# A change to a kernel

A Trainium2 kernel in raw Bass. Each change is traced through the code before it is run; then its result is given, and at the end why.

## The inputs

From the reference program:

~~~python
kernel_name = 'mk_flamingo_gated_d2_seqx_r8_71bb53'
~~~

The reference program's inputs, by name, type and shape:

~~~text
x: float32 [16, 64, 512]
ctx_1024: float32 [16, 64, 128]
_lenS2: int32 [16]
mask_SxS2_ff0: float32 [64, 64]
g_xattn: float32 [2]
g_ffn: float32 [2]
L0_xattn_L_sy: float32 [64, 64]
L0_xattn_L_gy_w: float32 [64, 128]
L0_xattn_L_gy_b: float32 [64]
L0_xattn_L_yy_w: float32 [512, 64]
L0_xattn_L_yy_b: float32 [512]
L0_xattn_L_ys: float32 [256, 512]
L0_xattn_L_ss: float32 [256, 64]
L0_xattn_L_gs_w: float32 [256, 128]
L0_xattn_L_gs_b: float32 [256]
L0_xattn_Wa_s: float32 [64, 64]
L0_xattn_Wa_h: float32 [64, 128]
L0_xattn_ba: float32 [64]
L0_xattn_conv_w: float32 [10, 1, 101]
L0_xattn_Wa_f: float32 [64, 10]
L0_xattn_va: float32 [64]
L0_ffn_gate_w: float32 [16, 512]
L0_ffn_bias: float32 [16]
L0_ffn_Wg: float32 [16, 256, 512]
L0_ffn_Wu: float32 [16, 256, 512]
L0_ffn_Wd: float32 [16, 512, 256]
L0_ffn_Sg: float32 [256, 512]
L0_ffn_Su: float32 [256, 512]
L0_ffn_Sd: float32 [512, 256]
L1_ffn_gate_w: float32 [16, 512]
L1_ffn_w_gate_up: float32 [16, 256, 512]
L1_ffn_w_down: float32 [16, 512, 128]
L1_ffn_shared_w_gate_up: float32 [1024, 512]
L1_ffn_shared_w_down: float32 [512, 512]
~~~

## The kernel

This version passes the check below. Parts that the changes do not touch are left out, as marked.

~~~python
from contextlib import ExitStack
import numpy as np
import concourse.bass as bass
from concourse import mybir
ALU = mybir.AluOpType
ACT = mybir.ActivationFunctionType
AX = mybir.AxisListType
F32 = mybir.dt.float32
F16 = mybir.dt.float16
BF16 = mybir.dt.bfloat16
I32 = mybir.dt.int32
U32 = mybir.dt.uint32
P = 128
B, L, H = 16, 64, 512
T, D, HS = 64, 128, 64
A, FCH, KW = 64, 10, 101
NTOK = B * L
NT = NTOK // P
HC = H // P
PAD = 13
KWP = KW + 2 * PAD
NU = T // 2
GROUPS = [(0, 12), (12, 18), (18, 32)]
CHUNKS = [(0, 6), (6, 12), (12, 18), (18, 25), (25, 32)]
E = 16
G, R, HD = 8, 4, 16
EPS = 1e-5
PSCALE = 1024.0
class Moe:
    def __init__(self, tag, inter, top, shared):
        self.tag, self.I, self.K, self.shared = tag, inter, top, shared
        self.IC = inter // P
        self.NB = NTOK * top // P + E - 1
        assert self.NB % 4 == 3
class Turn:
    def __init__(self, j, c):
        self.j, self.c = j, c
        self.par, self.slot = c % 2, c % 4
        self.n = 4 * j + c
        self.h = 2 * j + c // 2
        self.q = j + c // 4
    def next(self, d=1):
        return Turn(self.j, self.c + d)
MOES = [Moe("f0", 256, 4, 1), Moe("f1", 128, 2, 2)]
NEG = -1e30
# ... lines 46 to 68 left out
def build(nc, a, out, stage):
    _, where = constants()
    with ExitStack() as ctx:
        def sb(name, shape, dt=F32):
            return ctx.enter_context(nc.sbuf_tensor(name, shape, dt))
        def ps(name, shape=(P, 512)):
            return ctx.enter_context(nc.psum_tensor(name, list(shape), F32))
        def sem(name):
            return ctx.enter_context(nc.semaphore(name))
        bank = [ps(f"bank{i}") for i in range(8)]
        const = sb("const", [P, sum(n for _, n in where.values())])
        def cn(name, rows=P):
            at, n = where[name]
            return const[0:rows, at:at + n]
        ident = cn("ident")
        xres = sb("xres", [P, NT, H])
# ... lines 85 to 90 left out
        gates_g = sb("gates_g", [P, 4])
        ctxT = sb("ctxT", [D, T, B])
        ctxP = sb("ctxP", [P, 8, D])
        lens_i = sb("lens_i", [B, 1], I32)
        lens_f = sb("lens_f", [B, 1])
        maskb = sb("maskb", [B, T])
        lys = sb("lys", [P, HC, 4 * HS])
        lss = sb("lss", [HS, 4 * HS])
        lgs = sb("lgs", [D, 4 * HS])
        gsb = sb("gsb", [HS, 4])
        wasT = sb("wasT", [HS, 2, A])
        wahT = sb("wahT", [D, A])
        bacol = sb("bacol", [P, 1])
        convp = sb("convp", [FCH, KWP])
        wafT = sb("wafT", [FCH, A])
        va2 = sb("va2", [P, 2])
        lgyT = sb("lgyT", [D, HS])
        lsyT = sb("lsyT", [HS, HS])
        gyb = sb("gyb", [HS, 1])
        yyT = sb("yyT", [HS + 1, H])
        comb = sb("comb", [P, A])
        region = sb("region", [P, 3 * 4096])
        tr_f = region[:, 4096:8192]
        toep_w = region[:, 0:4096]
        toepA = toep_w[:, 0:2048].bitcast(BF16)
        toepB = toep_w[:, 2048:4096].bitcast(BF16)
        ctx3 = sb("ctx3", [P, 3, 8 * D], BF16)
        ctxr = sb("ctxr", [P, 8 * D])
        comb_d = nc.dram_tensor("comb_d", [P + T, A], F32).ap()
        enc = sb("enc", [P, NU * B])
        pre = region[0:HS, 8192:12288].rearrange("p (l g b) -> p l g b", l=L, g=4)
        ghist = sb("ghist", [D, L, B])
        shist = sb("shist", [HS, L + 1, B])
# ... lines 124 to 153 left out
        NYG = 8
        yrow = [hidT[:, i // 2, (i % 2) * H:(i % 2 + 1) * H] for i in range(NYG)]
        NBM = MOES[0].NB
        KM = MOES[0].K
# ... lines 158 to 192 left out
        hd = [nc.dram_tensor(f"hid_d{m}", [NTOK, H], F32).ap() for m in range(2)]
        yd = [nc.dram_tensor(f"y_d{m}", [mo.NB * P, H], F32).ap() for m, mo in enumerate(MOES)]
        amask = sb("amask", [P, T])
        ctxD = sb("ctxD", [P, B, D])
        qb = [sb(f"qb{i}", [P, R * L]) for i in range(2)]
# ... lines 198 to 201 left out
        ap_ = [encloc, pact]
        aT = [x[:, :].rearrange("p (c t) -> p c t", c=4) for x in (enc, th)]
        arec = [sb(f"arec{i}", [P, P]) for i in range(2)]
        attT = region[:, 8192:12288].rearrange("p (r t) -> p r t", r=R)
        def loc(u0, u1):
            n = max(n for n in range(3) if u0 >= GROUPS[n][0])
            return bank[(0, 1, 7)[n]][:, (u0 - GROUPS[n][0]) * B:(u1 - GROUPS[n][0]) * B]
        SW, RO, EB, AT, GT, RG = bank[4][:, 256:256 + B], bank[2], bank[3], bank[4], bank[5], bank[6]
        def gate(g):
            return RO[0:HS, 0:B] if g == 3 else RG[0:HS, g * B:(g + 1) * B]
        names = """x_in w_in dchain achain  rstd_rdy hid_rdy tr_rdy tr_used pre_mm pre_used toep_mm comb_rdy comb_st toep_in toep_hi toep_rest ctx_hi ctx_rest
        enc_mm enc_used w_ready init_rdy loc_rdy sw_rdy pact_rdy th_rdy al_rdy eb_rdy nmax_rdy p_rdy r_rdy at_rdy ae_rdy
        alT_rdy gt_rdy gT_rdy rg_rdy tg_rdy c2_rdy tc_rdy s_rdy prebuf_rdy ghist_rdy shist_rdy pb_free
        yg_mm yg_rdy y_mm x1_rdy out_done stat_rdy
        qkv_rdy as_mm  smx_rdy am_rdy aexp_rdy at_mm aT_rdy ao_mm ao_used attb_mm att_x""".split()
        for mo in MOES:
            names += [f"{mo.tag}_{n}" for n in """hid_st logit_mm  act_done exp_in route_oh pos_mm  hot_rdy hot_mm
            list_rdy eb_rdy w_in0 w_in1 w_in2 w_in3 xg_in0 xg_in1 xt_mm xt_rdy h_mm th_rdy  z_rdy zt_mm zt_rdy o_mm ob_rdy ob_st0 ob_st1
            sw_in sh_mm sh_th sh_z sh_zt sh_ztr sh_o sh_x yg_in0 yg_in1 yg_in2 yg_in3 yg_in4 yg_in5 yg_in6 yg_in7 yg_used""".split()]
        s = {n: sem(n) for n in names}
        block = ctx.enter_context(nc.Block())
        WLOADS = [(const[:, :], a["const"]), (ctxT[:, :, :], a["ctxT"]), (ctxP[:, :, :], a["ctxP"]), (lens_i[:, :], a["lens"]),
                  (lys[:, :, :], a["lysT"]), (lss[:, :], a["lssT"]), (lgs[:, :], a["lgsT"]), (gsb[:, :], a["gsb"]),
                  (wasT[:, 0, :], a["wasT"]), (wasT[:, 1, :], a["wasT"]), (wahT[:, :], a["wahT"]), (bacol[0:A, :], a["ba"]),
                  (bacol[A:P, :], a["ba"]), (wafT[:, :], a["wafT"]),
                  (lgyT[:, :], a["lgyT"]), (lsyT[:, :], a["lsyT"]), (gyb[:, :], a["gyb"]), (yyT[:, :], a["yyT"]),
                  (gates_g[:, :], a["gg"]), (gw[:, :, :, :], a["gw"]), (bias0[:, :], a["bias0"]),
                  (amask[0:T, :], a["amask"]), (amask[T:P, :], a["amask"]),
                  (ctxD[0:T, :, :], a["ctxD"]), (ctxD[T:P, :, :], a["ctxD"])]
        NW = len(WLOADS) + 3
        @block.sync
        def _(sp):
            for i in range(NT):
                sp.dma_start(xres[:, i, :], a["x"][i * P:(i + 1) * P, :]).then_inc(s["x_in"], 16)
            for dst, src in WLOADS:
                sp.dma_start(dst, src).then_inc(s["w_in"], 16)
            sp.wait_ge(s["init_rdy"], 1)
            sp.dma_start(convp[:, PAD:PAD + KW], a["convw"]).then_inc(s["w_in"], 16)
            sp.dma_start(va2[0:A, 1:2], a["va"]).then_inc(s["w_in"], 16)
            sp.dma_start(va2[A:P, 0:1], a["va"]).then_inc(s["w_in"], 16)
            sp.wait_ge(s["comb_rdy"], 1)
            sp.dma_start(comb_d[0:KWP, :], comb[0:KWP, :]).then_inc(s["comb_st"], 16)
            sp.wait_ge(s["comb_st"], 16)
            windows = bass.AP(comb_d.tensor, 0, [[A, T], [1, T * A]])
            for half in range(2):
                sp.dma_start(tr_f[half * T:(half + 1) * T, :], windows).then_inc(s["toep_in"], 16)
            def mixture(m):
                mo = MOES[m]
                q = lambda n: s[f"{mo.tag}_{n}"]
                for h in range(mo.shared):
                    if m == 0:
                        sp.wait_ge(s["yg_mm"], 1)
                    else:
                        sp.wait_ge(s["f0_o_mm"], 4 + MOES[0].NB)
                    sp.dma_start(wbuf1[h][:, :, :], a[f"s1_{m}"][h]).then_inc(q("sw_in"), 16)
                    sp.dma_start(wbuf2[h][:, :, :], a[f"s2_{m}"][h]).then_inc(q("sw_in"), 16)
                for i in range(NT):
                    sp.wait_ge(s["hid_rdy"], (2 * m + 1) * NT + i + 1)
                    sp.dma_start(hd[m][i * P:(i + 1) * P, :], hid[:, i, :]).then_inc(q("hid_st"), 16)
                sp.wait_ge(q("eb_rdy"), 1)
                sp.wait_ge(q("sh_o"), NT * mo.shared)
                def weights(b):
                    sp.wait_ge(q("o_mm"), b.n + 1)
                    e = sp.value_load(ebi[0:1, bass.ds(b.n, 1)], min_val=0, max_val=E - 1)
                    sp.dma_start(wbuf1[b.slot][:, :, 0:2 * mo.I], a[f"w1_{m}"][bass.ds(e, 1)].rearrange("x p c n -> (x p) c n")).then_inc(q(f"w_in{b.slot}"), 16)
                    sp.dma_start(wbuf2[b.slot][:, 0:mo.IC, :], a[f"w2_{m}"][bass.ds(e, 1)].rearrange("x p c n -> (x p) c n")).then_inc(q(f"w_in{b.slot}"), 16)
                def store(b):
                    sp.wait_ge(q("ob_rdy"), b.n + 2)
                    sp.dma_start(yd[m][bass.ds(b.n * P, P), :], ob[b.par][:, :]).then_inc(q(f"ob_st{b.par}"), 16)
                def step(b, more=True):
                    if more:
                        weights(b.next(3))
                    store(b)
                for c_ in range(3):
                    weights(Turn(0, c_))
                step(Turn(0, 0))
                with sp.Fori(0, (mo.NB - 7) // 4) as j:
                    for c_ in range(1, 5):
                        step(Turn(j, c_))
                for n in range(mo.NB - 6, mo.NB):
                    step(Turn(0, n), more=n + 3 < mo.NB)
            mixture(0)
            mixture(1)
            for i in range(NT):
                sp.wait_ge(s["f1_yg_used"], MOES[1].K * (i + 1))
                sp.dma_start(out[i * P:(i + 1) * P, :], xres[:, i, :]).then_inc(s["out_done"], 16)
            sp.wait_ge(s["out_done"], 16 * NT)
        @block.vector
        def _(v):
            ch = [0]
            def link(ins):
                ch[0] += 1
                ins.then_inc(s["dchain"], 1)
                v.wait_ge(s["dchain"], ch[0])
            v.memset(convp[:, :], 0.0)
            link(v.memset(va2[:, :], 0.0))
# ... lines 298 to 301 left out
            link(v.memset(yg[HS:HS + 1, :], 1.0))
            v.memset(prebuf[:, 0, 0:1], 0.0).then_inc(s["init_rdy"], 1)
            v.memset(ae[:, :, :], 0.0).then_inc(s["alT_rdy"], 1)
            v.memset(prebuf[:, 1, 0:1], 0.0).then_inc(s["s_rdy"], 1)
            def layernorm_stats():
                for i in range(NT):
                    ins = v.bn_stats(stats[:, i, :], xres[:, i, :])
                link(ins)
                for i in range(NT):
                    ins = v.bn_aggr(mv[:, i, :], stats[:, i, :])
                link(ins)
                v.tensor_scalar(vareps[:, :], mv[:, :, 1], EPS, None, ALU.add).then_inc(s["stat_rdy"], 1)
            def layernorm_apply(n):
                v.wait_ge(s["rstd_rdy"], n)
                if n >= 3:
                    v.wait_ge(s["f0_hid_st"], 16 * NT)
                for i in range(NT):
                    src, dst = xres[:, i, :], hid[:, i, :]
                    if n == 3:
                        src = src.rearrange("p (g r d) -> p g r d", g=G, r=R)
                        dst = dst.rearrange("p (r g d) -> p g r d", g=G, r=R)
                    v.tensor_scalar(dst, src, mv[:, i, 0:1], rstd[:, i:i + 1], ALU.subtract,
                                    ALU.mult).then_inc(s["hid_rdy"], 1)
            def transposed(n):
                for i in range(NT):
                    v.wait_ge(s["tr_rdy"], (n - 1) * NT + i + 1)
                    src = bank[i % 2][:, :].rearrange("p (c t) -> p c t", c=HC)
                    if n == 3:
                        dst = hidT[:, :, :].rearrange("p c t -> p (c t)").rearrange(
                            "p (b c l) -> p c l b", b=B, c=HC)[:, :, i * 8:(i + 1) * 8, :]
                        for c in range(HC):
                            ins = v.tensor_copy(dst[:, c], src[:, c].rearrange("p (l b) -> p l b", b=B))
                        ins.then_inc(s["tr_used"], 1)
                    else:
                        v.tensor_copy(hidT[:, :, i * P:(i + 1) * P], src).then_inc(s["tr_used"], 1)
            v.wait_ge(s["x_in"], 16 * NT)
            layernorm_stats()
            layernorm_apply(1)
            transposed(1)
            v.wait_ge(s["w_in"], 16 * NW)
            v.tensor_scalar(wasT[:, :, :], wasT[:, :, :], 0.5, None, ALU.mult)
            v.tensor_scalar(lsyT[:, :], lsyT[:, :], 0.5, None, ALU.mult)
            v.tensor_scalar(lgs[:, 2 * HS:3 * HS], lgs[:, 2 * HS:3 * HS], 2.0, None, ALU.mult)
            v.tensor_copy(lens_f[:, :], lens_i[:, :])
            for g in (0, 1, 3):
                v.tensor_scalar(lss[:, g * HS:(g + 1) * HS], lss[:, g * HS:(g + 1) * HS], 0.5, None, ALU.mult)
            link(v.memset(nmax[:, :], 0.0))
            v.tensor_scalar(maskb[:, :], cn("tcount", B), lens_f[:, 0:1], NEG, ALU.is_ge, ALU.mult).then_inc(s["w_ready"], 1)
            for n in range(8):
                g, hf = n // 2, n % 2
                v.wait_ge(s["pre_mm"], n + 1)
                v.tensor_scalar(pre[:, hf * 32:(hf + 1) * 32, g, :],
                                bank[n % 2][0:HS, :].rearrange("p (l b) -> p l b", b=B), gsb[:, g:g + 1],
                                2.0 if g == 2 else 1.0, ALU.add, ALU.mult).then_inc(s["pre_used"], 1)
            v.wait_ge(s["enc_mm"], 1)
            v.tensor_scalar(enc[:, :], bank[2][:, :], bacol[:, 0:1], None, ALU.add).then_inc(s["enc_used"], 1)
            v.wait_ge(s["toep_mm"], 1)
            v.tensor_scalar(comb[0:KWP, :], bank[3][0:KWP, 0:A], 1.0 / PSCALE, None, ALU.mult).then_inc(s["comb_rdy"], 1)
            cflat = ctxP[:, :, :].rearrange("p j d -> p (j d)")
            v.tensor_scalar(cflat, cflat, 1.0 / PSCALE, None, ALU.mult).then_inc(s["ctx_rest"], 1)
            v.wait_ge(s["ctx_hi"], 1)
            v.tensor_tensor(ctxr[:, :], cflat, ctx3[:, 0, :], ALU.subtract).then_inc(s["ctx_rest"], 1)
            v.wait_ge(s["ctx_hi"], 2)
            v.tensor_tensor(ctx3[:, 2, :], ctxr[:, :], ctx3[:, 1, :], ALU.subtract).then_inc(s["ctx_rest"], 1)
            v.wait_ge(s["toep_hi"], 1)
            v.tensor_tensor(tr_f[T:P, :], tr_f[T:P, :], toepA[T:P, :], ALU.subtract).then_inc(s["toep_rest"], 1)
            v.wait_ge(s["toep_hi"], 2)
            v.tensor_tensor(toepB[T:P, :], tr_f[T:P, :], toepA[T:P, :], ALU.subtract).then_inc(s["toep_rest"], 1)
            def encoder_location(n):
                u0, u1 = GROUPS[n]
                return v.tensor_tensor(encloc[:, u0 * B:u1 * B], enc[:, u0 * B:u1 * B], loc(u0, u1), ALU.add)
            v.wait_ge(s["loc_rdy"], 2)
            link(encoder_location(0))
            link(encoder_location(1))
            base = ch[0]
            UB = GROUPS[2][0]
            PER = 5
            with v.Fori(0, L) as l:
                k = [0]
                def clink(ins):
                    k[0] += 1
                    ins.then_inc(s["dchain"], 1)
                    v.wait_ge(s["dchain"], base + l * PER + k[0])
                v.wait_ge(s["sw_rdy"], l + 1)
                for n, (u0, u1) in enumerate(CHUNKS):
                    if u0 == UB:
                        v.wait_ge(s["loc_rdy"], 3 * l + 3)
                        clink(encoder_location(2))
                    sl = slice(u0 * B, u1 * B)
                    v.tensor_tensor(pact[:, sl].rearrange("p (u b) -> p u b", b=B),
                                    encloc[:, sl].rearrange("p (u b) -> p u b", b=B),
                                    SW.unsqueeze(1).broadcast_to([P, u1 - u0, B]), ALU.add).then_inc(s["pact_rdy"], 1)
                v.wait_ge(s["eb_rdy"], l + 1)
                v.tensor_reduce(nmax[:, :], EB[0:B, 0:T], AX.X, ALU.max, negate=True).then_inc(s["nmax_rdy"], 1)
                v.wait_ge(s["p_rdy"], l + 1)
                clink(v.reciprocal(rinv[:, :], psum_e[:, :]))
                v.tensor_scalar(pn[0:B, :].rearrange("p (r t) -> p r t", r=2), prob[:, :].unsqueeze(1).broadcast_to([B, 2, T]),
                                rinv[:, 0:1], PSCALE, ALU.mult, ALU.mult).then_inc(s["r_rdy"], 1)
                v.wait_ge(s["at_rdy"], l + 1)
                v.tensor_copy(al2[:, 0, :], AT[:, 0:B]).then_inc(s["al_rdy"], 1)
                halves = [(slice(h * T, (h + 1) * T), slice(h * 8, (h + 1) * 8)) for h in range(2)]
                for r_, b_ in halves:
                    v.tensor_copy(ae[r_, 0, b_], AT[r_, b_])
# ... lines 405 to 407 left out
                ins.then_inc(s["ae_rdy"], 1)
                v.tensor_tensor(al2[:, 1, :], AT[:, 0:B], al2[:, 0, :], ALU.subtract).then_inc(s["al_rdy"], 1)
                v.wait_ge(s["gt_rdy"], l + 1)
                v.wait_ge(s["ghist_rdy"], l + 1)
# ... lines 412 to 434 left out
            def route(m):
                mo = MOES[m]
                K, NB, NK = mo.K, mo.NB, NT * mo.K
# ... lines 438 to 444 left out
                else:
# ... lines 446 to 448 left out
                    v.tensor_tensor(sc2[:, :, :], lg, smax[:, :].unsqueeze(2).broadcast_to([P, NT, E]),
                                    ALU.subtract).then_inc(q("exp_in"), 1)
                    v.wait_ge(q("act_done"), 1)
                    link(v.tensor_reduce(wsum[:, :], sc[:, :, :], AX.X, ALU.add))
# ... lines 453 to 488 left out
                link(v.tensor_reduce(ebf[:, 0:NB], ecmp[:, 0:NB, :], AX.X, ALU.add))
                v.tensor_scalar(ebi[:, 0:NB], ebf[:, 0:NB], float(E - 1), None, ALU.min).then_inc(q("eb_rdy"), 1)
                link(v.scalar_tensor_tensor(place[:, :, :], bstart[:, :].unsqueeze(1).broadcast_to([P, NT, E]), float(P),
                                            cum[:, :, :], ALU.mult, ALU.add))
# ... lines 493 to 515 left out
            def shared(m):
                mo = MOES[m]
                q = lambda n: s[f"{mo.tag}_{n}"]
                N = NT * mo.shared
                def inner(n):
                    p_ = n % 2
                    hb = bank[p_]
                    v.wait_ge(q("sh_th"), n + 1)
                    link(v.scalar_tensor_tensor(ga[p_][:, :], gth[p_][:, :], 1.0, hb[:, 0:256], ALU.add, ALU.mult))
                    v.tensor_tensor(zb[p_][:, :], ga[p_][:, :], hb[:, 256:512], ALU.mult).then_inc(q("sh_z"), 1)
                def outer(n):
                    p_ = n % 2
                    v.wait_ge(q("sh_zt"), n + 1)
                    v.tensor_copy(zT[p_][:, :, :], bank[2][:, 0:256].rearrange("p (c t) -> p c t", c=2)).then_inc(q("sh_ztr"), 1)
                    v.wait_ge(q("sh_o"), n + 1)
                    i = n % NT
                    if n >= NT:
                        v.wait_ge(q("sh_x"), n - NT + 1)
                    v.scalar_tensor_tensor(xres[:, i, :], bank[3 + p_][:, :], halfg[:, 2 + m:3 + m], xres[:, i, :],
                                           ALU.mult, ALU.add).then_inc(q("sh_x"), 1)
# ... lines 536 to 540 left out
            def experts(m):
                mo = MOES[m]
                I, IC = mo.I, mo.IC
                q = lambda n: s[f"{mo.tag}_{n}"]
                base = ch[0]
                def inner(b):
                    v.wait_ge(q("th_rdy"), b.n + 1)
                    v.scalar_tensor_tensor(ga[b.par][:, 0:I], gth[b.par][:, 0:I], 1.0, bank[2 + b.par][:, 0:I], ALU.add,
                                           ALU.mult).then_inc(s["dchain"], 1)
                    v.wait_ge(s["dchain"], base + 1 + b.n)
                    v.tensor_tensor(zb[b.par][:, 0:I], ga[b.par][:, 0:I], bank[2 + b.par][:, I:2 * I], ALU.mult).then_inc(q("z_rdy"), 1)
                def outer(b):
                    v.wait_ge(q("zt_mm"), b.n + 1)
                    v.tensor_copy(zT[b.par][:, 0:IC, :], bank[4][:, 0:I].rearrange("p (c t) -> p c t", c=IC)).then_inc(q("zt_rdy"), 1)
                def step(b, first=False):
                    if not first:
                        outer(b.next(-1))
                    inner(b)
# ... lines 559 to 579 left out
            def attention():
                base = ch[0]
                def scores(n, par):
                    v.wait_ge(s["as_mm"], n + 1)
                    v.wait_ge(s["aexp_rdy"], n + 1)
                    sb_ = bank[par][:, :].rearrange("p (g t) -> p g t", g=G)
                    v.tensor_tensor(sm[par][:, :, :], sb_, amask[:, :].unsqueeze(1).broadcast_to([P, G, T]),
                                    ALU.add).then_inc(s["smx_rdy"], 1)
                    v.wait_ge(s["smx_rdy"], n + 1)
                    v.tensor_reduce(amax[par][:, :], sm[par][:, :, :], AX.X, ALU.max).then_inc(s["dchain"], 1)
                    v.wait_ge(s["dchain"], base + 1 + n)
                    v.tensor_tensor(sm[par][:, :, :], sm[par][:, :, :], amax[par][:, :].unsqueeze(2).broadcast_to([P, G, T]),
                                    ALU.subtract).then_inc(s["am_rdy"], 1)
                def norm(n, par, b, rp):
                    v.wait_ge(s["ao_mm"], n + 5)
                    v.reciprocal(arec[par][:, :], bank[4 + par][:, P:2 * P]).then_inc(s["ao_used"], 1)
                    v.wait_ge(s["ao_used"], 2 * n + 5)
                    dst = attT[:, :, :].rearrange("p r (l b) -> p b r l", b=B)[:, bass.ds(b, 1), 2 * rp:2 * rp + 2, :]
                    v.tensor_tensor(dst, bank[4 + par][:, 0:P].rearrange("p (x r l) -> p x r l", x=1, r=2),
                                    arec[par][:, :].rearrange("p (x r l) -> p x r l", x=1, r=2), ALU.mult).then_inc(s["ao_used"], 1)
                def step(n, q_, b, first=False, last=False):
                    if not last:
                        scores(n, q_ % 2)
                    if not first:
                        norm(n - 2, q_ % 2, b - 1, q_ % 2)
                N = 2 * B
                v.sem_inc(s["ao_used"], 4)
                for n in range(2):
                    step(n, n, 0, first=True)
                with v.Fori(0, (N - 4) // 4) as j:
                    for q_ in range(4):
                        step(4 * j + 2 + q_, q_, 2 * j + 1 + q_ // 2)
                for n in range(N - 2, N + 2):
                    step(n, n, n // 2, last=n >= N)
                ch[0] += N
                for i in range(NT):
# ... lines 616 to 636 left out
            route(1)
            shared(1)
            experts(1)
            combine(1)
        @block.gpsimd
        def _(g):
            def rstds(n):
                g.wait_ge(s["stat_rdy"], n)
                g.tensor_tensor(rstd[:, :], vareps[:, :], cn("half")[:, 0:NT], ALU.pow).then_inc(s["rstd_rdy"], 1)
            g.wait_ge(s["w_in"], 16 * NW)
            rstds(1)
            g.wait_ge(s["pre_used"], 8)
            g.wait_ge(s["init_rdy"], 1)
            g.memset(shist[:, 0, :], 0.0).then_inc(s["shist_rdy"], 1)
            g.memset(ghist[:, 0, :], 0.0).then_inc(s["ghist_rdy"], 1)
            g.wait_ge(s["pb_free"], 1)
            g.tensor_copy(prebuf[:, :, :], pre[:, 0, :, :]).then_inc(s["prebuf_rdy"], 1)
            def keep(l):
                g.wait_ge(s["gT_rdy"], l + 1)
                g.tensor_copy(ghist[:, l, :], gT[:, :]).then_inc(s["ghist_rdy"], 1)
                g.wait_ge(s["s_rdy"], l + 2)
                g.tensor_copy(shist[:, l + 1, :], s2[:, :]).then_inc(s["shist_rdy"], 1)
            with g.Fori(0, L - 1) as l:
                g.wait_ge(s["pb_free"], l + 2)
                g.tensor_copy(prebuf[:, :, :], pre[:, l + 1, :, :]).then_inc(s["prebuf_rdy"], 1)
                keep(l)
            keep(L - 1)
            def gathers(m):
                mo = MOES[m]
                q = lambda n: s[f"{mo.tag}_{n}"]
                g.wait_ge(q("list_rdy"), 1)
                g.wait_ge(q("hid_st"), 16 * NT)
                for b in range(mo.NB):
                    g.wait_ge(q("xt_mm"), b + 1)
                    g.indirect_dma_start(out=xg[b % 2][:, :], out_offset=None, in_=hd[m],
                                         in_offset=bass.IndirectOffsetOnAxis(ap=tli[:, b:b + 1], axis=0)).then_inc(q(f"xg_in{b % 2}"), 16)
                for par in range(2):
                    g.wait_ge(q(f"ob_st{par}"), 16 * (mo.NB // 2 + 2 - par))
                for n in range(NT * mo.K):
                    if n >= NYG:
                        g.wait_ge(q("yg_used"), n - NYG + 1)
                    g.indirect_dma_start(out=yrow[n % NYG][:, :], out_offset=None, in_=yd[m],
                                         in_offset=bass.IndirectOffsetOnAxis(ap=sloti[:, n:n + 1], axis=0)).then_inc(q(f"yg_in{n % NYG}"), 16)
            def attention_operands():
                g.wait_ge(s["tr_used"], 3 * NT)
                qT = hidT[:, :, :].rearrange("p c t -> p (c t)").rearrange("p (b x) -> p b x", b=B)
                def batch(b, par):
                    g.wait_ge(s["ao_mm"], 2 * b + 2)
                    g.tensor_copy(qb[par][:, :], qT[:, bass.ds(b, 1), :].rearrange("p x y -> p (x y)"))
                    g.tensor_tensor(kb[par][:, :, :], ctxT[:, :, bass.ds(b, 1)].rearrange("p t x -> p x t").broadcast_to([P, G, T]),
                                    cn("gmask").unsqueeze(2).broadcast_to([P, G, T]), ALU.mult)
                    g.tensor_tensor(vb[par][:, :], ctxD[:, bass.ds(b, 1), :].rearrange("p x y -> p (x y)"), cn("vmask"),
                                    ALU.mult).then_inc(s["qkv_rdy"], 1)
                with g.Fori(0, B // 2) as j:
                    batch(2 * j, 0)
                    batch(2 * j + 1, 1)
            rstds(2)
            gathers(0)
            rstds(3)
            attention_operands()
            rstds(4)
            gathers(1)
        @block.scalar
        def _(c):
            c.preload_act_table(ACT.Tanh)
            c.wait_ge(s["w_in"], 16 * NW)
            c.activation(gates_g[:, :], gates_g[:, :], ACT.Tanh).then_inc(s["achain"], 1)
            c.wait_ge(s["ctx_rest"], 1)
            c.copy(ctx3[:, 0, :], ctxP[:, :, :].rearrange("p j d -> p (j d)")).then_inc(s["ctx_hi"], 1)
            c.wait_ge(s["ctx_rest"], 2)
            c.copy(ctx3[:, 1, :], ctxr[:, :]).then_inc(s["ctx_hi"], 1)
            c.wait_ge(s["toep_in"], 32)
            c.copy(toepA[:, :], tr_f[:, :]).then_inc(s["toep_hi"], 1)
            c.wait_ge(s["toep_rest"], 1)
            c.copy(toepA[T:P, :], tr_f[T:P, :]).then_inc(s["toep_hi"], 1)
            with c.Fori(0, L) as l:
                for n, (u0, u1) in enumerate(CHUNKS):
                    c.wait_ge(s["pact_rdy"], 5 * l + n + 1)
                    c.activation(th[:, u0 * B:u1 * B], pact[:, u0 * B:u1 * B], ACT.Tanh).then_inc(s["th_rdy"], 1)
                c.wait_ge(s["nmax_rdy"], l + 1)
                c.activation(prob[:, :], EB[0:B, 0:T], ACT.Exp, bias=nmax[:, 0:1],
                             accum_out=psum_e[:, :]).then_inc(s["p_rdy"], 1)
# ... lines 719 to 729 left out
            def mixture(m):
                mo = MOES[m]
                I = mo.I
                q = lambda n: s[f"{mo.tag}_{n}"]
                lg = bank[6][:, 0:NT * E].rearrange("p (i e) -> p i e", e=E)
                if m == 0:
                    c.wait_ge(q("logit_mm"), 1)
                    c.activation(sc[:, :, :], lg, ACT.Tanh, scale=0.5).then_inc(q("act_done"), 1)
                else:
                    c.wait_ge(q("exp_in"), 1)
                    c.activation(sc[:, :, :], sc2[:, :, :], ACT.Exp).then_inc(q("act_done"), 1)
                for n in range(NT * mo.shared):
                    c.wait_ge(q("sh_mm"), n + 1)
                    if n >= 2:
                        c.wait_ge(q("sh_z"), n - 1)
                    c.activation(gth[n % 2][:, :], bank[n % 2][:, 0:256], ACT.Tanh, scale=0.5).then_inc(q("sh_th"), 1)
                def turned(b):
                    c.wait_ge(q("xt_mm"), b.n + 3)
                    c.copy(xgT[b.par][:, :, :], bank[b.par][:, :].rearrange("p (c t) -> p c t", c=HC)).then_inc(q("xt_rdy"), 1)
                def inner(b):
                    c.wait_ge(q("h_mm"), b.n + 1)
                    c.activation(gth[b.par][:, 0:I], bank[2 + b.par][:, 0:I], ACT.Tanh, scale=0.5).then_inc(q("th_rdy"), 1)
                def out_(b):
                    c.wait_ge(q("o_mm"), b.n + 5)
                    c.wait_ge(q(f"ob_st{b.par}"), 16 * (b.h + 1))
                    c.mul(ob[b.par][:, :], bank[5][:, :], 0.5).then_inc(q("ob_rdy"), 1)
                def step(b, first=False, last=False):
                    if not last:
                        turned(b.next())
                    if not first:
                        out_(b.next(-1))
                    inner(b)
                for par in range(2):
                    c.sem_inc(q(f"ob_st{par}"), 16)
                c.sem_inc(q("ob_rdy"), 1)
                turned(Turn(0, 0))
                step(Turn(0, 0), first=True)
                with c.Fori(0, (mo.NB - 3) // 4) as j:
                    for c_ in range(1, 5):
                        step(Turn(j, c_))
                step(Turn(0, mo.NB - 2))
                step(Turn(0, mo.NB - 1), last=True)
                out_(Turn(0, mo.NB - 1))
            def attention():
                def probs(n, par):
                    c.wait_ge(s["am_rdy"], n + 1)
                    c.activation(ap_[par][:, :], sm[par][:, :, :].rearrange("p g t -> p (g t)"), ACT.Exp).then_inc(s["aexp_rdy"], 1)
                def turned(n, par):
                    c.wait_ge(s["at_mm"], n + 1)
                    c.copy(aT[par][:, :, :], bank[2 + par][:, :].rearrange("p (c t) -> p c t", c=4)).then_inc(s["aT_rdy"], 1)
                def step(n, q_, first=False, last=False):
                    if not last:
                        probs(n, q_ % 2)
                    if not first:
                        turned(n - 1, (q_ + 1) % 2)
                N = 2 * B
# ... lines 786 to 797 left out
        def _(t):
            def turn_hidden(n):
                for i in range(NT):
                    t.wait_ge(s["hid_rdy"], (n - 1) * NT + i + 1)
                    if i >= 2:
                        t.wait_ge(s["tr_used"], (n - 1) * NT + i - 1)
                    for c in range(HC):
                        ins = t.transpose(bank[i % 2][:, c * P:(c + 1) * P], hid[:, i, c * P:(c + 1) * P], ident)
                    ins.then_inc(s["tr_rdy"], 1)
            t.wait_ge(s["w_in"], 16 * NW)
            turn_hidden(1)
            t.wait_ge(s["w_ready"], 1)
            t.wait_ge(s["tr_used"], NT)
            for n in range(8):
                gi, hf = n // 2, n % 2
                if n >= 2:
                    t.wait_ge(s["pre_used"], n - 1)
                for c in range(HC):
                    ins = t.matmul(bank[n % 2][0:HS, :], lys[:, c, gi * HS:(gi + 1) * HS],
                                   hidT[:, c, hf * 512:(hf + 1) * 512], start=(c == 0), stop=(c == HC - 1))
                ins.then_inc(s["pre_mm"], 1)
            for t2 in range(2):
                ins = t.matmul(bank[2][t2 * A:(t2 + 1) * A, :], wahT[:, :], ctxT[:, 1 - t2:T:2, :], start=True, stop=True)
            ins.then_inc(s["enc_mm"], 1)
            t.matmul(bank[3][0:KWP, 0:A], convp[:, :], wafT[:, :], start=True, stop=True).then_inc(s["toep_mm"], 1)
            t.wait_ge(s["pre_used"], 8)
            t.wait_ge(s["enc_used"], 1)
            t.wait_ge(s["comb_rdy"], 1)
            t.wait_ge(s["ctx_rest"], 3)
            t.wait_ge(s["toep_rest"], 2)
            t.transpose(bank[7][0:B, 0:B], ident[0:B, 0:B], ident[0:B, 0:B]).then_inc(s["pb_free"], 1)
            FIRST = [u0 for u0, _ in GROUPS]
            def locations(us, parts=3, first=0):
                for u in us:
                    w = slice((NU - 1 - u) * P, (NU - u) * P)
                    dst = loc(u, u + 1)
                    if first == 0:
                        t.matmul(dst, toepA[:, w], al2[:, 0, :], start=(u in FIRST), stop=False)
                        ins = t.matmul(dst, toepB[T:P, w], al2[T:P, 0, :], start=False, stop=False)
                    if parts == 3:
                        ins = t.matmul(dst, toepA[:, w], al2[:, 1, :], start=False, stop=(u + 1 in FIRST or u == NU - 1))
                return ins
            U0, U2 = 9, 27
# ... lines 841 to 845 left out
            with t.Fori(0, L) as l:
                t.wait_ge(s["prebuf_rdy"], l + 1)
                t.wait_ge(s["s_rdy"], l + 1)
                t.matmul(SW, wasT[:, :, :].rearrange("p r a -> p (r a)"), s2[:, :], start=True,
                         stop=True).then_inc(s["sw_rdy"], 1)
                locations(range(U2, NU)).then_inc(s["loc_rdy"], 1)
                t.matmul(EB[0:B, 0:T], ident[0:B, 0:B], maskb[:, :], start=True, stop=False)
                for n, (u0, u1) in enumerate(CHUNKS):
                    t.wait_ge(s["th_rdy"], 5 * l + n + 1)
# ... lines 855 to 885 left out
            for n in range(2):
                t.matmul(bank[2 + n][0:HS, :], lgyT[:, :], ghist[:, n * 32:(n + 1) * 32, :], start=True, stop=False)
                t.matmul(bank[2 + n][0:HS, :], lsyT[:, :], shist[:, n * 32:(n + 1) * 32, :], start=False,
                         stop=True).then_inc(s["yg_mm"], 1)
            for i in range(NT):
                t.wait_ge(s["yg_rdy"], i // 4 + 1)
                if i >= 2:
                    t.wait_ge(s["x1_rdy"], i - 1)
                t.matmul(bank[i % 2][:, :], yg[:, i * P:(i + 1) * P], yyT[:, :], start=True, stop=True).then_inc(s["y_mm"], 1)
            def mixture(m):
                mo = MOES[m]
                I, IC, K, NB = mo.I, mo.IC, mo.K, mo.NB
                q = lambda n: s[f"{mo.tag}_{n}"]
                t.wait_ge(s["tr_used"], (2 * m + 2) * NT)
                for i in range(NT):
                    for c in range(HC):
# ... lines 902 to 904 left out
                def sh_in(n):
                    h, i, p_ = n // NT, n % NT, n % 2
                    t.wait_ge(q("sw_in"), 32 * mo.shared)
                    if n >= 2:
                        t.wait_ge(q("sh_z"), n - 1)
                    for c in range(HC):
                        ins = t.matmul(bank[p_][:, :], hidT[:, c, i * P:(i + 1) * P], wbuf1[h][:, c, :], start=(c == 0),
                                       stop=(c == HC - 1))
                    ins.then_inc(q("sh_mm"), 1)
                def sh_turn(n):
                    t.wait_ge(q("sh_z"), n + 1)
                    if n >= 1:
                        t.wait_ge(q("sh_ztr"), n)
                    for c in range(2):
                        ins = t.transpose(bank[2][:, c * P:(c + 1) * P], zb[n % 2][:, c * P:(c + 1) * P], ident)
                    ins.then_inc(q("sh_zt"), 1)
                def sh_out(n):
                    t.wait_ge(q("sh_ztr"), n + 1)
                    if n >= 2:
                        t.wait_ge(q("sh_x"), n - 1)
                    for c in range(2):
                        ins = t.matmul(bank[3 + n % 2][:, :], zT[n % 2][:, c, :], wbuf2[n // NT][:, c, :], start=(c == 0),
                                       stop=(c == 1))
                    ins.then_inc(q("sh_o"), 1)
                t.wait_ge(q("route_oh"), 1)
                rhs = msum[:, :, :].rearrange("p i e -> p (i e)")
                t.matmul(bank[7][:, 0:NT * E], cn("before"), rhs, start=True, stop=True)
                t.matmul(bank[7][:, NT * E:2 * NT * E], cn("ones"), rhs, start=True, stop=True).then_inc(q("pos_mm"), 1)
                for n in range(NT * K):
                    t.wait_ge(q("hot_rdy"), n + 1)
                    t.matmul(bank[6][:, 0:2 * NB], lowhot[n % 4][:, :], highhot[n % 4][:, :, 0:NB], start=(n == 0),
                             stop=(n == NT * K - 1)).then_inc(q("hot_mm"), 1)
                N = NT * mo.shared
# ... lines 938 to 944 left out
                def turn(b):
                    t.wait_ge(q(f"xg_in{b.par}"), 16 * (b.h + 1))
                    for c in range(HC):
                        ins = t.transpose(bank[b.par][:, c * P:(c + 1) * P], xg[b.par][:, c * P:(c + 1) * P], ident)
                    ins.then_inc(q("xt_mm"), 1)
                def inner(b):
                    t.wait_ge(q(f"w_in{b.slot}"), 32 * (b.q + 1))
                    t.wait_ge(q("xt_rdy"), b.n + 1)
                    for c in range(HC):
                        ins = t.matmul(bank[2 + b.par][:, 0:2 * I], xgT[b.par][:, c, :], wbuf1[b.slot][:, c, 0:2 * I], start=(c == 0),
                                       stop=(c == HC - 1))
                    ins.then_inc(q("h_mm"), 1)
                def zturn(b):
                    t.wait_ge(q("z_rdy"), b.n + 1)
                    for c in range(IC):
                        ins = t.transpose(bank[4][:, c * P:(c + 1) * P], zb[b.par][:, c * P:(c + 1) * P], ident)
                    ins.then_inc(q("zt_mm"), 1)
                def outer(b):
                    t.wait_ge(q("zt_rdy"), b.n + 1)
                    t.wait_ge(q("ob_rdy"), b.n + 1)
                    for c in range(IC):
                        ins = t.matmul(bank[5][:, :], zT[b.par][:, c, :], wbuf2[b.slot][:, c, :], start=(c == 0), stop=(c == IC - 1))
                    ins.then_inc(q("o_mm"), 1)
                def step(b, first=False, last=False):
                    if not last:
                        turn(b.next())
                    if not first:
                        zturn(b.next(-1))
                    inner(b)
                    if not first:
                        outer(b.next(-1))
# ... lines 976 to 986 left out
            def attention():
                def scores(n, par, bpar, b, rp):
                    t.wait_ge(s["qkv_rdy"], b + 1)
                    t.matmul(bank[par][:, :], qb[bpar][:, rp * P:(rp + 1) * P], kb[bpar][:, :, :], start=True,
                             stop=True).then_inc(s["as_mm"], 1)
                def turn(n, par):
                    t.wait_ge(s["aexp_rdy"], n + 3)
                    for c in range(4):
                        ins = t.transpose(bank[2 + par][:, c * P:(c + 1) * P], ap_[par][:, c * P:(c + 1) * P], ident)
                    ins.then_inc(s["at_mm"], 1)
                def values(n, par, bpar):
                    t.wait_ge(s["aT_rdy"], n + 1)
                    t.wait_ge(s["ao_used"], 2 * n + 2)
                    for c in range(4):
                        t.matmul(bank[4 + par][32 * c:32 * c + 32, 0:P], vb[bpar][:, 32 * c:32 * c + 32], aT[par][:, c, :],
                                 start=True, stop=True)
                    for c in range(4):
                        ins = t.matmul(bank[4 + par][32 * c:32 * c + 32, P:2 * P], cn("vmask")[:, 0:32], aT[par][:, c, :],
                                       start=True, stop=True)
                    ins.then_inc(s["ao_mm"], 1)
                def step(n, q_, b, bq, scr=True, trn=True, val=True):
                    if scr:
                        scores(n, q_ % 2, bq % 2, b, q_ % 2)
                    if trn:
                        turn(n - 1, (q_ + 1) % 2)
                    if val:
                        values(n - 2, q_ % 2, (bq + 1) % 2)
                N = 2 * B
                t.sem_inc(s["ao_mm"], 4)
                t.wait_ge(s["tr_used"], 3 * NT)
                for n in range(2):
                    step(n, n, 0, 0, trn=n >= 1, val=False)
# ... lines 1019 to 1036 left out
def up_layout(w):
    n, rows, _ = w.shape
    return w.reshape(n, rows, HC, P).transpose(0, 3, 2, 1)
def down_layout(w):
    n, _, inner = w.shape
    return w.reshape(n, H, inner // P, P).transpose(0, 3, 2, 1)
def kernel(**inp):
# ... lines 1044 to 1083 left out
    aps = {k: nc.dram_tensor("in_" + k, list(x.shape), mybir.dt.from_np(x.dtype), kind="ExternalInput").ap()
           for k, x in arrays.items()}
    out = nc.dram_tensor("out_0", [NTOK, H], F32, kind="ExternalOutput").ap()
# ... lines 1087 to 1090 left out
~~~

## The check

Each version is built for the chip and then run in the instruction-level simulator with its race detector on. The run must end, and the outputs must be finite and agree with the reference within bounds. A version can fail by a data race, a semaphore race, a deadlock, NaN or inf, wrong values, a read of memory that it has not written, or a refusal by the build. The simulator fills memory that was never written with NaN and refuses most reads of bytes that still belong to an earlier tile.

## Change 1, to the kernel above

~~~diff
--- before.py
+++ after.py
@@ -97,7 +97,7 @@
         lys = sb("lys", [P, HC, 4 * HS])
         lss = sb("lss", [HS, 4 * HS])
         lgs = sb("lgs", [D, 4 * HS])
-        gsb = sb("gsb", [HS, 4])
+        gsb = sb("gsb", [P, 4])
         wasT = sb("wasT", [HS, 2, A])
         wahT = sb("wahT", [D, A])
         bacol = sb("bacol", [P, 1])
@@ -209,7 +209,7 @@
         SW, RO, EB, AT, GT, RG = bank[4][:, 256:256 + B], bank[2], bank[3], bank[4], bank[5], bank[6]
         def gate(g):
             return RO[0:HS, 0:B] if g == 3 else RG[0:HS, g * B:(g + 1) * B]
-        names = """x_in w_in dchain achain  rstd_rdy hid_rdy tr_rdy tr_used pre_mm pre_used toep_mm comb_rdy comb_st toep_in toep_hi toep_rest ctx_hi ctx_rest
+        names = """x_in e_in w_in l_in dchain achain  rstd_rdy hid_rdy tr_rdy tr_used pre_mm pre_used toep_mm comb_rdy comb_st toep_in toep_hi toep_rest ctx_hi ctx_rest
         enc_mm enc_used w_ready init_rdy loc_rdy sw_rdy pact_rdy th_rdy al_rdy eb_rdy nmax_rdy p_rdy r_rdy at_rdy ae_rdy
         alT_rdy gt_rdy gT_rdy rg_rdy tg_rdy c2_rdy tc_rdy s_rdy prebuf_rdy ghist_rdy shist_rdy pb_free
         yg_mm yg_rdy y_mm x1_rdy out_done stat_rdy
@@ -220,31 +220,36 @@
             sw_in sh_mm sh_th sh_z sh_zt sh_ztr sh_o sh_x yg_in0 yg_in1 yg_in2 yg_in3 yg_in4 yg_in5 yg_in6 yg_in7 yg_used""".split()]
         s = {n: sem(n) for n in names}
         block = ctx.enter_context(nc.Block())
-        WLOADS = [(const[:, :], a["const"]), (ctxT[:, :, :], a["ctxT"]), (ctxP[:, :, :], a["ctxP"]), (lens_i[:, :], a["lens"]),
-                  (lys[:, :, :], a["lysT"]), (lss[:, :], a["lssT"]), (lgs[:, :], a["lgsT"]), (gsb[:, :], a["gsb"]),
-                  (wasT[:, 0, :], a["wasT"]), (wasT[:, 1, :], a["wasT"]), (wahT[:, :], a["wahT"]), (bacol[0:A, :], a["ba"]),
-                  (bacol[A:P, :], a["ba"]), (wafT[:, :], a["wafT"]),
+        ELOADS = [(const[:, :], a["const"]), (ctxT[:, :, :], a["ctxT"]), (wahT[:, :], a["wahT"]), (bacol[0:A, :], a["ba"]),
+                  (bacol[A:P, :], a["ba"]), (wafT[:, :], a["wafT"]), (convp[:, PAD:PAD + KW], a["convw"])]
+        WLOADS = [(gsb[0:HS, :], a["gsb"]), (gsb[HS:P, :], a["gsb"]), (lys[:, :, :], a["lysT"]), (ctxP[:, :, :], a["ctxP"]),
+                  (lens_i[:, :], a["lens"]), (lss[:, :], a["lssT"]), (lgs[:, :], a["lgsT"]),
+                  (wasT[:, 0, :], a["wasT"]), (wasT[:, 1, :], a["wasT"]),
                   (lgyT[:, :], a["lgyT"]), (lsyT[:, :], a["lsyT"]), (gyb[:, :], a["gyb"]), (yyT[:, :], a["yyT"]),
                   (gates_g[:, :], a["gg"]), (gw[:, :, :, :], a["gw"]), (bias0[:, :], a["bias0"]),
-                  (amask[0:T, :], a["amask"]), (amask[T:P, :], a["amask"]),
+                  (va2[0:A, 1:2], a["va"]), (va2[A:P, 0:1], a["va"])]
+        LLOADS = [(amask[0:T, :], a["amask"]), (amask[T:P, :], a["amask"]),
                   (ctxD[0:T, :, :], a["ctxD"]), (ctxD[T:P, :, :], a["ctxD"])]
-        NW = len(WLOADS) + 3
+        NE, NW, NL = len(ELOADS), len(WLOADS), len(LLOADS)
         @block.sync
         def _(sp):
+            for dst, src in ELOADS[:-1]:
+                sp.dma_start(dst, src).then_inc(s["e_in"], 16)
+            sp.wait_ge(s["init_rdy"], 1)
+            dst, src = ELOADS[-1]
+            sp.dma_start(dst, src).then_inc(s["e_in"], 16)
             for i in range(NT):
                 sp.dma_start(xres[:, i, :], a["x"][i * P:(i + 1) * P, :]).then_inc(s["x_in"], 16)
             for dst, src in WLOADS:
                 sp.dma_start(dst, src).then_inc(s["w_in"], 16)
-            sp.wait_ge(s["init_rdy"], 1)
-            sp.dma_start(convp[:, PAD:PAD + KW], a["convw"]).then_inc(s["w_in"], 16)
-            sp.dma_start(va2[0:A, 1:2], a["va"]).then_inc(s["w_in"], 16)
-            sp.dma_start(va2[A:P, 0:1], a["va"]).then_inc(s["w_in"], 16)
             sp.wait_ge(s["comb_rdy"], 1)
             sp.dma_start(comb_d[0:KWP, :], comb[0:KWP, :]).then_inc(s["comb_st"], 16)
             sp.wait_ge(s["comb_st"], 16)
             windows = bass.AP(comb_d.tensor, 0, [[A, T], [1, T * A]])
             for half in range(2):
                 sp.dma_start(tr_f[half * T:(half + 1) * T, :], windows).then_inc(s["toep_in"], 16)
+            for dst, src in LLOADS:
+                sp.dma_start(dst, src).then_inc(s["l_in"], 16)
             def mixture(m):
                 mo = MOES[m]
                 q = lambda n: s[f"{mo.tag}_{n}"]
@@ -334,6 +339,11 @@
                         ins.then_inc(s["tr_used"], 1)
                     else:
                         v.tensor_copy(hidT[:, :, i * P:(i + 1) * P], src).then_inc(s["tr_used"], 1)
+            v.wait_ge(s["e_in"], 16 * NE)
+            v.wait_ge(s["toep_mm"], 1)
+            v.tensor_scalar(comb[0:KWP, :], bank[3][0:KWP, 0:A], 1.0 / PSCALE, None, ALU.mult).then_inc(s["comb_rdy"], 1)
+            v.wait_ge(s["enc_mm"], 1)
+            v.tensor_scalar(enc[:, :], bank[2][:, :], bacol[:, 0:1], None, ALU.add).then_inc(s["enc_used"], 1)
             v.wait_ge(s["x_in"], 16 * NT)
             layernorm_stats()
             layernorm_apply(1)
@@ -347,26 +357,27 @@
                 v.tensor_scalar(lss[:, g * HS:(g + 1) * HS], lss[:, g * HS:(g + 1) * HS], 0.5, None, ALU.mult)
             link(v.memset(nmax[:, :], 0.0))
             v.tensor_scalar(maskb[:, :], cn("tcount", B), lens_f[:, 0:1], NEG, ALU.is_ge, ALU.mult).then_inc(s["w_ready"], 1)
-            for n in range(8):
-                g, hf = n // 2, n % 2
-                v.wait_ge(s["pre_mm"], n + 1)
-                v.tensor_scalar(pre[:, hf * 32:(hf + 1) * 32, g, :],
-                                bank[n % 2][0:HS, :].rearrange("p (l b) -> p l b", b=B), gsb[:, g:g + 1],
-                                2.0 if g == 2 else 1.0, ALU.add, ALU.mult).then_inc(s["pre_used"], 1)
-            v.wait_ge(s["enc_mm"], 1)
-            v.tensor_scalar(enc[:, :], bank[2][:, :], bacol[:, 0:1], None, ALU.add).then_inc(s["enc_used"], 1)
-            v.wait_ge(s["toep_mm"], 1)
-            v.tensor_scalar(comb[0:KWP, :], bank[3][0:KWP, 0:A], 1.0 / PSCALE, None, ALU.mult).then_inc(s["comb_rdy"], 1)
             cflat = ctxP[:, :, :].rearrange("p j d -> p (j d)")
             v.tensor_scalar(cflat, cflat, 1.0 / PSCALE, None, ALU.mult).then_inc(s["ctx_rest"], 1)
+            v.wait_ge(s["toep_hi"], 1)
+            v.tensor_tensor(tr_f[T:P, :], tr_f[T:P, :], toepA[T:P, :], ALU.subtract).then_inc(s["toep_rest"], 1)
             v.wait_ge(s["ctx_hi"], 1)
             v.tensor_tensor(ctxr[:, :], cflat, ctx3[:, 0, :], ALU.subtract).then_inc(s["ctx_rest"], 1)
-            v.wait_ge(s["ctx_hi"], 2)
-            v.tensor_tensor(ctx3[:, 2, :], ctxr[:, :], ctx3[:, 1, :], ALU.subtract).then_inc(s["ctx_rest"], 1)
-            v.wait_ge(s["toep_hi"], 1)
-            v.tensor_tensor(tr_f[T:P, :], tr_f[T:P, :], toepA[T:P, :], ALU.subtract).then_inc(s["toep_rest"], 1)
-            v.wait_ge(s["toep_hi"], 2)
-            v.tensor_tensor(toepB[T:P, :], tr_f[T:P, :], toepA[T:P, :], ALU.subtract).then_inc(s["toep_rest"], 1)
+            for n in range(4):
+                gp, hf = n // 2, n % 2
+                v.wait_ge(s["pre_mm"], n + 1)
+                for h in range(2):
+                    g, rows = 2 * gp + h, slice(h * HS, (h + 1) * HS)
+                    ins = v.tensor_scalar(pre[:, hf * 32:(hf + 1) * 32, g, :],
+                                          bank[4 + n][rows, :].rearrange("p (l b) -> p l b", b=B), gsb[rows, g:g + 1],
+                                          2.0 if g == 2 else 1.0, ALU.add, ALU.mult)
+                ins.then_inc(s["pre_used"], 1)
+                if n == 0:
+                    v.wait_ge(s["ctx_hi"], 2)
+                    v.tensor_tensor(ctx3[:, 2, :], ctxr[:, :], ctx3[:, 1, :], ALU.subtract).then_inc(s["ctx_rest"], 1)
+                if n == 1:
+                    v.wait_ge(s["toep_hi"], 2)
+                    v.tensor_tensor(toepB[T:P, :], tr_f[T:P, :], toepA[T:P, :], ALU.subtract).then_inc(s["toep_rest"], 1)
             def encoder_location(n):
                 u0, u1 = GROUPS[n]
                 return v.tensor_tensor(encloc[:, u0 * B:u1 * B], enc[:, u0 * B:u1 * B], loc(u0, u1), ALU.add)
@@ -603,6 +614,7 @@
                     if not first:
                         norm(n - 2, q_ % 2, b - 1, q_ % 2)
                 N = 2 * B
+                v.wait_ge(s["l_in"], 16 * NL)
                 v.sem_inc(s["ao_used"], 4)
                 for n in range(2):
                     step(n, n, 0, first=True)
@@ -643,9 +655,9 @@
             def rstds(n):
                 g.wait_ge(s["stat_rdy"], n)
                 g.tensor_tensor(rstd[:, :], vareps[:, :], cn("half")[:, 0:NT], ALU.pow).then_inc(s["rstd_rdy"], 1)
-            g.wait_ge(s["w_in"], 16 * NW)
+            g.wait_ge(s["e_in"], 16 * NE)
             rstds(1)
-            g.wait_ge(s["pre_used"], 8)
+            g.wait_ge(s["pre_used"], 4)
             g.wait_ge(s["init_rdy"], 1)
             g.memset(shist[:, 0, :], 0.0).then_inc(s["shist_rdy"], 1)
             g.memset(ghist[:, 0, :], 0.0).then_inc(s["ghist_rdy"], 1)
@@ -678,6 +690,7 @@
                     g.indirect_dma_start(out=yrow[n % NYG][:, :], out_offset=None, in_=yd[m],
                                          in_offset=bass.IndirectOffsetOnAxis(ap=sloti[:, n:n + 1], axis=0)).then_inc(q(f"yg_in{n % NYG}"), 16)
             def attention_operands():
+                g.wait_ge(s["l_in"], 16 * NL)
                 g.wait_ge(s["tr_used"], 3 * NT)
                 qT = hidT[:, :, :].rearrange("p c t -> p (c t)").rearrange("p (b x) -> p b x", b=B)
                 def batch(b, par):
@@ -703,10 +716,10 @@
             c.activation(gates_g[:, :], gates_g[:, :], ACT.Tanh).then_inc(s["achain"], 1)
             c.wait_ge(s["ctx_rest"], 1)
             c.copy(ctx3[:, 0, :], ctxP[:, :, :].rearrange("p j d -> p (j d)")).then_inc(s["ctx_hi"], 1)
+            c.wait_ge(s["toep_in"], 32)
+            c.copy(toepA[:, :], tr_f[:, :]).then_inc(s["toep_hi"], 1)
             c.wait_ge(s["ctx_rest"], 2)
             c.copy(ctx3[:, 1, :], ctxr[:, :]).then_inc(s["ctx_hi"], 1)
-            c.wait_ge(s["toep_in"], 32)
-            c.copy(toepA[:, :], tr_f[:, :]).then_inc(s["toep_hi"], 1)
             c.wait_ge(s["toep_rest"], 1)
             c.copy(toepA[T:P, :], tr_f[T:P, :]).then_inc(s["toep_hi"], 1)
             with c.Fori(0, L) as l:
@@ -804,23 +817,21 @@
                     for c in range(HC):
                         ins = t.transpose(bank[i % 2][:, c * P:(c + 1) * P], hid[:, i, c * P:(c + 1) * P], ident)
                     ins.then_inc(s["tr_rdy"], 1)
-            t.wait_ge(s["w_in"], 16 * NW)
+            t.wait_ge(s["e_in"], 16 * NE)
+            t.matmul(bank[3][0:KWP, 0:A], convp[:, :], wafT[:, :], start=True, stop=True).then_inc(s["toep_mm"], 1)
+            for t2 in range(2):
+                ins = t.matmul(bank[2][t2 * A:(t2 + 1) * A, :], wahT[:, :], ctxT[:, 1 - t2:T:2, :], start=True, stop=True)
+            ins.then_inc(s["enc_mm"], 1)
             turn_hidden(1)
             t.wait_ge(s["w_ready"], 1)
             t.wait_ge(s["tr_used"], NT)
-            for n in range(8):
-                gi, hf = n // 2, n % 2
-                if n >= 2:
-                    t.wait_ge(s["pre_used"], n - 1)
+            for n in range(4):
+                gp, hf = n // 2, n % 2
                 for c in range(HC):
-                    ins = t.matmul(bank[n % 2][0:HS, :], lys[:, c, gi * HS:(gi + 1) * HS],
+                    ins = t.matmul(bank[4 + n][:, :], lys[:, c, gp * 2 * HS:(gp + 1) * 2 * HS],
                                    hidT[:, c, hf * 512:(hf + 1) * 512], start=(c == 0), stop=(c == HC - 1))
                 ins.then_inc(s["pre_mm"], 1)
-            for t2 in range(2):
-                ins = t.matmul(bank[2][t2 * A:(t2 + 1) * A, :], wahT[:, :], ctxT[:, 1 - t2:T:2, :], start=True, stop=True)
-            ins.then_inc(s["enc_mm"], 1)
-            t.matmul(bank[3][0:KWP, 0:A], convp[:, :], wafT[:, :], start=True, stop=True).then_inc(s["toep_mm"], 1)
-            t.wait_ge(s["pre_used"], 8)
+            t.wait_ge(s["pre_used"], 4)
             t.wait_ge(s["enc_used"], 1)
             t.wait_ge(s["comb_rdy"], 1)
             t.wait_ge(s["ctx_rest"], 3)
~~~

### Trace

1. The diff, hunk by hunk.
 - `gsb` grows from `[HS, 4]` to `[P, 4]`.
 - Names: `e_in` and `l_in` are added.
 - Load lists: `ELOADS`, `WLOADS` and `LLOADS` replace one list. `convp` moves into `ELOADS`, `va2` into `WLOADS`, `amask` and `ctxD` into `LLOADS`.
 - SP: `ELOADS` go first, with the `init_rdy` wait ahead of `convp`. Then come x, `WLOADS`, the comb store, the windows into `tr_f`, and `LLOADS`.
 - Vector start: the `comb` (bank 3) and `enc` (bank 2) evacuations move ahead of layernorm.
 - Vector setup: the pre loop goes from 8 trips to 4 trips of two instructions over banks 4 to 7. The ctx and toep splits are interleaved with it.
 - Vector attention: a wait on `l_in`.
 - GpSimd: first wait on `e_in`, `pre_used` 8 becomes 4, and `attention_operands` waits on `l_in`.
 - Scalar: the `toepA` copy moves ahead of the second ctx copy.
 - Tensor: first wait on `e_in`, toep and enc matmuls first, four 128-column pre chains, `pre_used` 4.

2. Load counts and completeness.
 - `ELOADS` has const, ctxT, wahT, ba twice, wafT and convw: NE = 7, so the waits are for 112.
 - `WLOADS` has gsb twice, lysT, ctxP, lens, lssT, lgsT, wasT twice, lgyT, lsyT, gyb, yyT, gg, gw, bias0 and va twice: NW = 18, 288.
 - NL = 4, 64.
 - Every old entry appears in one list. All three semaphores are waited on only at their full total, so partial DMA increments cannot satisfy a wait early.

3. Semaphore number. The global names were 62 and each of the two MoEs has 44, which makes 150. Two more give 152. The Trainium skill gives 256 per NeuronCore.

4. Can SP's early wait form a cycle? SP issues six loads, then `sp.wait_ge(s["init_rdy"], 1)`. Vector increments `init_rdy` on the `prebuf` memset, before any printed wait on a load; its `link` waits use only its own `dchain`. Lines 298 to 301 are left out. The new `v.wait_ge(s["e_in"], 16 * NE)` stands after the memsets, so no printed cycle exists.

5. Is `convp` whole when Tensor reads it? The memset zeroes it, then the `init_rdy` memset later on the same in-order queue completes, then the DMA writes columns 13 to 113, then `e_in` reaches 112, then Tensor runs `t.matmul(bank[3][0:KWP, 0:A], convp[:, :], wafT[:, :], ...)`. Both the padding and the middle are ordered before the read. `va2` DMAs also follow the same SP wait.

6. Early matmuls against early evacuations. Tensor writes bank 3 (`toep_mm` 1), then both halves of bank 2 (`enc_mm` 1), then enters `turn_hidden(1)`, which needs `hid_rdy`. Vector waits `toep_mm`, then `enc_mm`, then `x_in`, and later produces `hid_rdy`. The orders agree, so no cycle. The transposes use banks 0 and 1 while Vector reads 2 and 3, so there is no bank collision. `bacol` is in `ELOADS`. Reuse of bank 2 and bank 3 is behind Tensor's `enc_used` and `comb_rdy` waits.

7. Tensor and GpSimd lost their `w_in` wait: who covers the bytes?
 - Tensor's `lys` read stands after `t.wait_ge(s["w_ready"], 1)`. Vector raises that after `v.wait_ge(s["w_in"], 16 * NW)` and after scaling `lss`, `lgs`, `wasT` and `lsyT`. Later weights inherit it.
 - `ident`, `ctxT`, `wahT`, `wafT` are under `e_in`.
 - GpSimd's first read of `cn("half")` is const, under `e_in`. Its later `ctxT` is too, and `ctxD` is under `l_in`.
 - Scalar keeps `w_in`, and its loop reads follow `pact_rdy`, hence Vector's `e_in`.

8. Four pre chains. `lys[:, c, gp*128:(gp+1)*128]` puts gate 2gp on output rows 0 to 63 and gate 2gp+1 on rows 64 to 127.
 - n = 0: gates 0 and 1, hf 0, bank 4.
 - n = 1: same gates, hf 1, bank 5.
 - n = 3: gates 2 and 3, hf 1, bank 7.
 Vector's h = 0, 1 gives g = 2gp + h, matching. The factor 2.0 still goes to g = 2. All eight (g, hf) blocks of `pre` are written. A bank holds exactly 512 fp32, one bank per chain, with `start=(c == 0)`.

9. The old `pre_used` backpressure is gone. Is any bank rewritten too soon? Banks 4, 5, 6, 7 are written once each and have no earlier printed user. The next printed touch, the transpose into `bank[7]`, follows `t.wait_ge(s["pre_used"], 4)`. Banks 0 and 1, later used by `loc`, were drained by `tr_used` NT. The increment on the second Vector instruction of a trip also covers the first, as that queue is strict FIFO.

10. Operand legality of the upper half: input bank rows 64 to 127, scalar `gsb[rows, g:g+1]` also at 64, output `pre` at partition 0. The pointer scalar starts with the tensor input. There is only one tensor input and it is in PSUM, so the Trainium skill's condition for a hanging instruction, two SBUF tensor inputs in different quadrants, is not met. That model treats input and output start quadrants separately; a change of quadrant only holds the instruction. `gsb` is loaded on both halves under `w_in`. A `[64, 4]` buffer already reserved its bytes on every partition, so no space is added.

11. The interleaved splits, value by value.
 - Vector scales `cflat` (`ctx_rest` 1). Scalar copies `ctx3[:, 0]` (`ctx_hi` 1), waits `toep_in` 32, copies `toepA` (`toep_hi` 1).
 - Vector waits `toep_hi` 1, subtracts in `tr_f` (`toep_rest` 1), waits `ctx_hi` 1, makes `ctxr` (`ctx_rest` 2).
 - Scalar makes `ctx3[:, 1]` (`ctx_hi` 2), then rewrites `toepA[T:P]` (`toep_hi` 2).
 - Vector after n = 0 waits `ctx_hi` 2; after n = 1 waits `toep_hi` 2.
 Each wait is met by something already issued. The same-engine reads of `ctxr` and the altered `tr_f` pass through Scalar's semaphores, which closes the Vector read-after-write. Tensor issues all four chains before waiting for `ctx_rest` 3 and `toep_rest` 2, so `pre_mm` cannot be stuck.

12. Does the early `tr_f` write meet another user? Formerly `comb_rdy` came after all pre matmuls; now the window DMAs into `region[:, 4096:8192]` can run during layernorm and the transposes, and `toepA` in `region[:, 0:4096]` during the pre matmuls. `pre` is at 8192 and above, disjoint. If `hid` or `hidT` were views of `region`, this would be a race; their declarations are left out. The printed evidence is against it: four `wbuf1` slots of 2048 and four `wbuf2` slots of 1024 make 12288, the size of `region`. Their first load waits for `yg_mm`, after the loop that reads the Toeplitz tables, and `hidT` is live together with `wbuf1` in `sh_in`. No printed line makes `hid` or `hidT` overlap `region`.

13. Late loads. `amask` is read in `scores` after Vector's `l_in` wait, `ctxD` in `batch` after GpSimd's. SP issues `LLOADS` straight after the windows, before `mixture(0)`, so neither wait depends on attention. `pre_used` now ends at 4, and both printed waits on it ask for 4. Attention is partly left out.

14. No fault follows from the printed lines. The riskiest new access is the early write of `tr_f` and `toepA`; printed uses of `region` are disjoint at that time. The next riskiest is the reading of PSUM rows 64 to 127 into partition 0, closed by `gsb[HS:P, :]` being loaded and by the single tensor input. The forecast is a pass, with an unseen alias as the main remaining doubt.

Verdict before the run: it passes the check (chance of passing: 86 in 100).

### Result

The version passed the check.

## Why change 1 passed

A near version deadlocked:

~~~text
DeadlockException: Deadlock detected!
simulate(): machine quiescent with 20 timeline(s) still parked — deadlock:
  core 0 I-2187: parked on SemWait { wait: SyncWait { sync_type: semaphore, id: 111, ant_name: Some("pre_used"), wait_mode: sem_ge_imm, wait_value: Some(4), wait_reg: None }, receive_overhead_ns: 8 }
  core 0 I-2804: parked on SemWait { wait: SyncWait { sync_type: semaphore, id: 119, ant_name: Some("ctx_rest"), wait_mode: sem_ge_imm, wait_value: Some(2), wait_reg: None }, receive_overhead_ns: 8 }
[cut]
~~~

From that version to this one:

~~~diff
--- before.py
+++ after.py
@@ -717,8 +717,8 @@
             c.wait_ge(s["ctx_rest"], 1)
             c.copy(ctx3[:, 0, :], ctxP[:, :, :].rearrange("p j d -> p (j d)")).then_inc(s["ctx_hi"], 1)
+            c.wait_ge(s["toep_in"], 32)
+            c.copy(toepA[:, :], tr_f[:, :]).then_inc(s["toep_hi"], 1)
             c.wait_ge(s["ctx_rest"], 2)
             c.copy(ctx3[:, 1, :], ctxr[:, :]).then_inc(s["ctx_hi"], 1)
-            c.wait_ge(s["toep_in"], 32)
-            c.copy(toepA[:, :], tr_f[:, :]).then_inc(s["toep_hi"], 1)
             c.wait_ge(s["toep_rest"], 1)
             c.copy(toepA[T:P, :], tr_f[T:P, :]).then_inc(s["toep_hi"], 1)
~~~

The change could most easily have broken at the crossed waits of Vector and Scalar. Vector now runs `v.wait_ge(s["toep_hi"], 1)` before the `ctxr` subtract, and that subtract is what raises `ctx_rest` to 2. The rule comes from the code: Scalar must therefore raise `toep_hi` to 1 before it waits for `ctx_rest` 2. It does, since `c.copy(toepA[:, :], tr_f[:, :])` stands ahead of `c.wait_ge(s["ctx_rest"], 2)`. The copy's other need, `toep_in` 32, rests on `comb_rdy`, which Vector raises earlier.

The near version kept Scalar's old order. Scalar then parked on `ctx_rest` 2, as I-2804 shows (the engine is not named; the only printed wait for that value is Scalar's). Vector, likely among the cut entries, waited for `toep_hi` 1 behind it. Vector never reached the pre loop, so `pre_used` stayed short of 4. I-2187 is that wait, on Tensor or GpSimd; the message does not say which.

In the kernel before the change, Scalar's same old order was safe because Vector made `ctxr` and `ctx3[:, 2, :]` before waiting for `toep_hi`.

The trace in hindsight. The forecast was right. Step 11 decided it: it followed each value of `ctx_rest`, `ctx_hi`, `toep_rest` and `toep_hi` in the new order and found every wait met by an earlier instruction; the near version breaks exactly that chain. It did not single this out: step 14 called the early writes of `tr_f` and `toepA` the riskiest access. The recount gives 7, 18 and 4 loads and 62 + 2 × 44 + 2 = 152 semaphores. Step 12 rested partly on left-out declarations, with the `wbuf1` and `wbuf2` sizes inferred from their use. Steps 4 and 13 also noted left-out lines. The pass settles the doubt about an alias with `region` for the simulator, not for the chip.

To carry over. When waits on two engines that feed each other are reordered, walk both queues together and check that each wait's increment stands before any instruction that itself waits on the other engine's later value. A reorder on only one of the two, as of Vector without Scalar in the near version, can close a cycle.
